# A change to a kernel

A Trainium2 kernel in raw Bass. Each change is traced through the code before it is run; then its result is given, and at the end why.

## The inputs

From the reference program:

~~~python
kernel_name = 'mk_macaron_d1_jaxref_r8_90f061'
~~~

The reference program's inputs, by name, type and shape:

~~~text
L0_attn_x: float32 [8, 1024, 128]
L0_attn_W_in: float32 [128, 772]
L0_attn_conv_w: float32 [512, 4]
L0_attn_conv_b: float32 [512]
L0_attn_dt_bias: float32 [4]
L0_attn_A_log: float32 [4]
L0_attn_D: float32 [4]
L0_attn_norm_w: float32 [256]
L0_attn_W_out: float32 [256, 128]
L0_ffn_router_w: float32 [8, 128]
L0_ffn_w_gate: float32 [8, 128, 256]
L0_ffn_w_up: float32 [8, 128, 256]
L0_ffn_w_down: float32 [8, 256, 128]
~~~

## The kernel

This version passes the check below. Parts that the changes do not touch are left out, as marked.

~~~python
import concourse.bass as bass
from concourse import mybir
from contextlib import ExitStack
P = 128
D = 128
BATCH, SEQ = 8, 1024
N = BATCH * SEQ
TILES = N // P
E = 8
H = 256
WROW = 4 * H + 4 * D
DOWN = 4 * H
LN_EPS = 1e-5
INNER = 2 * D
HEADS, HD = 4, 64
STATE = 128
# ... lines 17 to 20 left out
CT = SEQ // P
FLOOR = -110.0
SPARE = E // 2
# ... lines 24 to 34 left out
        self.index, self.first, self.tiles, self.pair, self.home = index, first, tiles, pair, home
# ... lines 36 to 39 left out
    out, first, pair = [], 0, 0
    for i, (n, home) in enumerate(zip(sizes, homes)):
        out.append(Group(i, first, n, pair, home))
        first, pair = out[-1].end, out[-1].pair_end
    return out
HOMES = (8, 16, 16, 24)
LAYER1 = groups_of((8, 16, 16, 24), (0, 1, 2, 3))
LAYER2 = groups_of((24, 16, 16, 8), (3, 1, 2, 0))
# ... lines 48 to 51 left out
    def __init__(self, eng, sem, base=0):
        self.eng, self.sem, self.base, self.n = eng, sem, base, 0
# ... lines 54 to 57 left out
def bc(ap, shape):
    return ap.broadcast_to(shape)
# ... lines 60 to 62 left out
def build(nc, io, out):
    ctx = ExitStack()
    with ctx:
        def sb(name, shape, dt=fp32):
            return ctx.enter_context(nc.sbuf_tensor(name, shape, dt))
        def sem(name):
            return ctx.enter_context(nc.semaphore(name))
# ... lines 70 to 75 left out
        x_sb = sb("x_sb", [P, TILES, D])
        xn_sb = sb("xn_sb", [P, TILES, D])
        ident = sb("ident", [P, P])
        before_bf = sb("before_bf", [P, P], bf16)
        ones_bf = sb("ones_bf", [P, P], bf16)
        upto = sb("upto", [P, P])
        after = sb("after", [P, P])
        ones = sb("ones", [P, P])
# ... lines 84 to 93 left out
        dt_bias = sb("dt_bias", [P, HEADS])
        neg_a = sb("neg_a", [P, HEADS])
        d_skip = sb("d_skip", [P, HEADS])
        SIDE = CH * SEQ + CT * ZW
        shared = sb("shared", [P, 2 * SIDE], f32r)
        w_res = shared[:, 0:E * WROW].rearrange("p (e f) -> p e f", e=E)
        w_dram = nc.dram_tensor("w_split", (E * P, WROW), fp32, kind="Internal").ap()
        xd_dram = [nc.dram_tensor(f"x_dispatched{h}", ((2 * (n + SPARE) - 1) * P, D), fp32, kind="Internal").ap()
                   for h, n in enumerate(HOMES)]
        yd_dram = [nc.dram_tensor(f"y_dispatched{h}", ((2 * (n + SPARE) - 1) * P, D), fp32, kind="Internal").ap()
                   for h, n in enumerate(HOMES)]
        def rsqrt(c, r, v, tmp):
            c(nc.vector.tensor_scalar(r.bitcast(i32), v.bitcast(i32), -0.5, float(0x5F3759DF), ALU.mult, ALU.add))
            for _ in range(3):
                c(nc.vector.tensor_tensor(tmp, r, r, ALU.mult))
                c(nc.vector.scalar_tensor_tensor(out=tmp, in0=tmp, scalar=-0.5, in1=v, op0=ALU.mult, op1=ALU.mult))
                c(nc.vector.scalar_tensor_tensor(out=r, in0=tmp, scalar=1.5, in1=r, op0=ALU.add, op1=ALU.mult))
# ... lines 111 to 116 stand in the diff
                self.st = sb("ln_stats", [P, CT, 6])
                self.mv = sb("ln_moments", [P, CT, 2])
                self.var = sb("ln_var", [P, CT])
# ... lines 120 to 125 stand in the diff
                for c in range(CT):
                    last = nc.vector.bn_aggr(self.mv[:, c, :], self.st[:, c, :])
# ... lines 128 to 143 stand in the diff
            def __init__(self, tb):
                self.w_in = tb("w_in", [D, ZW + CONV])
                self.cw = tb("conv_w_rows", [D, CONV_K, CONV])
                self.scaled = tb("w_scaled", [D, CONV])
                self.norm_w = tb("norm_w", [P, 2])
# ... lines 149 to 152 left out
            def load(self, sp):
                for to, of in ((self.w_in[:], io["W_in"]), (self.cw[:], io["conv_wT"].partition_broadcast(P)),
                               (conv_b[:], io["conv_bT"]), (w_out[:], io["W_out"].rearrange("(c p) d -> p c d", p=P)),
                               (self.norm_w[:], io["norm_wT"]), (dt_bias[:], io["dt_bias"].partition_broadcast(P)),
                               (neg_a[:], io["A_log"].partition_broadcast(P)), (d_skip[:], io["D"].partition_broadcast(P))):
# ... lines 158 to 176 left out
            def act_end(self, act):
                act.wait_ge(self.s_al, 1)
                nc.scalar.activation(neg_a[:], neg_a[:], ACT.Exp).then_inc(self.s_a, 1)
# ... lines 180 to 182 left out
        class Setup:
            def __init__(self):
                self.s_x = [sem(f"x_loaded{b}") for b in range(BATCH)]
# ... lines 186 to 202 left out
            def fill(self, sp, home):
                rows = 2 * (HOMES[home] + SPARE) * P
# ... lines 205 to 207 left out
                sp.dma_start(most, bc(zeros[:].unsqueeze(1), list(most.shape))).then_inc(self.s_fill[home], 16)
                sp.dma_start(rest, zeros[:, 0:3 * D]).then_inc(self.s_fill[home], 16)
            def high(self, act, e):
# ... lines 211 to 214 left out
                nc.scalar.activation(down[:, :, 0, :], down[:, :, 1, :].bitcast(fp32), ACT.Copy).then_inc(self.s_high, 1)
            def low(self, dve, e):
# ... lines 217 to 250 left out
        class Combine:
# ... lines 252 to 258 left out
            def wait_done(self, eng, tiles):
                eng.wait_ge(self.s_both, tiles + self.shift)
# ... lines 261 to 270 left out
            def dve(self, dve, t):
# ... lines 272 to 274 left out
                nc.vector.scalar_tensor_tensor(out=x_sb[:, t, :], in0=y[0][:], scalar=gate[:, 0, t:t + 1],
                                               in1=x_sb[:, t, :], op0=ALU.mult, op1=ALU.add).then_inc(self.s_one, 1)
                dve.wait_ge(self.s_one, n + 1)
                nc.vector.scalar_tensor_tensor(out=x_sb[:, t, :], in0=y[1][:], scalar=gate[:, 1, t:t + 1],
                                               in1=x_sb[:, t, :], op0=ALU.mult, op1=ALU.add).then_inc(self.s_both, 1)
        class Router:
            def __init__(self, tag, tb, groups):
# ... lines 282 to 307 left out
                self.s_xn = sem(f"{tag}_normed")
# ... lines 309 to 322 left out
            def stats(self, dve, c, tiles, first):
                for t in tiles:
                    last = nc.vector.bn_stats(self.st[:, t - first, :], x_sb[:, t, :])
                c(last)
            def moments(self, dve, c, first, n):
                for j in range(n):
                    last = nc.vector.bn_aggr(self.mv[:, j, :], self.st[:, j, :])
                c(last)
                self.factors(dve, c, first, n)
            def factors(self, dve, c, first, n):
                c(nc.vector.tensor_scalar(self.var[:, 0:n], self.mv[:, 0:n, 1], LN_EPS, None, ALU.add))
                need(dve, self.s_xn, first // 2)
                rsqrt(c, self.rstd[:, 0:n], self.var[:, 0:n], self.newton[:, 0:n])
                nc.vector.scalar_tensor_tensor(out=self.shift[:, 0:n], in0=self.mv[:, 0:n, 0], scalar=-1.0,
# ... lines 337 to 346 stand in the diff
                need(pe, self.s_xT, k - reused + 1)
                for j in range(2):
                    last = pe.transpose(ps[:, j * P:(j + 1) * P], xn_sb[:, 2 * k + j, :], ident[:])
                last.then_inc(self.s_tr, 1)
            def xT_copy(self, act, k, ps):
                need(act, self.s_lg, k - 3)
                act.wait_ge(self.s_tr, k + 1)
                nc.scalar.activation(self.xT[k % 4][:], ps, ACT.Copy).then_inc(self.s_xT, 1)
# ... lines 355 to 400 left out
            def bases(self, dve, c, g, ps, ps_total):
                n = g.tiles
                full = [P, n, E]
                at = self.at[:, 0:n, :]
# ... lines 405 to 417 left out
            def rows(self, dve, c, g):
                n = g.tiles
                tiles = slice(g.first, g.end)
                work, work2, at = self.work[:, 0:n, :], self.work2[:, 0:n], self.at[:, 0:n, :]
# ... lines 422 to 459 left out
        class Experts:
            def __init__(self, tag, tb, groups, router):
# ... lines 462 to 478 left out
                self.s_sg = sem(f"{tag}_silu")
# ... lines 480 to 485 left out
                self.s_y = sem(f"{tag}_out_rows")
# ... lines 487 to 490 left out
            def rows(self, dram, i):
                at = 2 * (i - self.group[i].pair) * P
                return dram[self.group[i].home][at:at + self.live(i) * P, :].rearrange("(j p) d -> p j d", p=P)
            def load(self, sp, i):
# ... lines 495 to 497 left out
                sp.dma_start(self.xr[i % XB][:, 0:self.live(i), :], self.rows(xd_dram, i)).then_inc(self.s_xr[i % XB], 16)
            def store(self, sp, i):
                sp.wait_ge(self.s_y, i + 1)
                need(sp, self.s_yo[i % 2], 16 * (i // 2))
                sp.dma_start(self.rows(yd_dram, i), self.yr[i % 2][:, 0:self.live(i), :]).then_inc(self.s_yo[i % 2], 16)
# ... lines 503 to 523 left out
            def gate_up(self, pe, i):
# ... lines 525 to 527 left out
                for u in range(self.live(i)):
                    w = self.weights(i, u)
                    to = b_gu[i % 2][:, u * 512:(u + 1) * 512]
                    high, low = self.xh[i % 3][:, u * P:(u + 1) * P], self.xl[i % 3][:, u * P:(u + 1) * P]
# ... lines 532 to 543 left out
            def down(self, pe, i):
                pe.wait_ge(self.s_hl, i + 1)
                need(pe, self.s_y, i)
                for u in range(self.live(i)):
                    w = self.weights(i, u)
                    to = b_dn[:, u * 2 * D:(u + 1) * 2 * D]
                    for c in range(2):
                        at = DOWN + c * 2 * D
# ... lines 552 to 554 left out
            def silu(self, act, i):
# ... lines 556 to 558 left out
                nc.scalar.activation(self.sg[i % 2][:, 0:n, :], b_gu[i % 2][:].rearrange("p (u f) -> p u f", u=2)[:, 0:n, 0:H],
                                     ACT.Silu).then_inc(self.s_sg, 1)
# ... lines 561 to 566 left out
            def x_high(self, act, i):
# ... lines 568 to 570 left out
                nc.scalar.activation(self.xh[i % 3][:, 0:n], b_x[:, 0:n], ACT.Copy).then_inc(self.s_xh, 1)
            def out_low(self, act, i):
# ... lines 573 to 575 left out
                nc.scalar.activation(self.yl[i % 2][:, 0:n, :], both[:, 0:n, 1, :], ACT.Copy).then_inc(self.s_ylow, 1)
            def hidden(self, dve, i):
                dve.wait_ge(self.s_sg, i + 1)
# ... lines 579 to 595 left out
            def out_rows(self, dve, i):
# ... lines 597 to 600 left out
                nc.vector.tensor_tensor(self.yr[i % 2][:, 0:n, :], both[:, 0:n, 0, :], self.yl[i % 2][:, 0:n, :], ALU.add
                                        ).then_inc(self.s_y, 1)
# ... lines 603 to 629 left out
        def mixer(tmp, r, s_w2, setup):
            def tb(name, shape, dt=fp32):
                return tmp.enter_context(nc.sbuf_tensor(name, shape, dt))
            combine = Combine(tb, 0, LAYER1)
            xTb = [tb("xT_high", [D, 4 + SEQ], f32r), tb("xT_low", [D, 4 + SEQ], f32r)]
            side = [shared[:, s * SIDE:(s + 1) * SIDE].bitcast(fp32) for s in range(2)]
            cT = [[side[s][:, k * SEQ:(k + 1) * SEQ] for k in range(CH)] for s in range(2)]
            zr = [side[s][:, CH * SEQ:].rearrange("p (c w) -> p c w", w=ZW) for s in range(2)]
            dt = [tb(f"dt{s}", [P, CT, HEADS]) for s in range(2)]
            da = [tb(f"da{s}", [P, CT, HEADS]) for s in range(2)]
# ... lines 640 to 647 stand in the diff
            mm = [tb(f"mix{i}", [P, HEADS, P]) for i in range(2)]
            xdt = [tb(f"x_dt{i}", [P, HEADS, HD]) for i in range(2)]
            xw = [tb(f"x_end{i}", [P, HEADS, HD]) for i in range(2)]
            xsd = [tb(f"x_skip{i}", [P, HEADS, HD]) for i in range(2)]
            state = tb("state", [STATE, HEADS, HD])
            y = [tb(f"y{i}", [P, HEADS, HD]) for i in range(2)]
            junk = tb("squares", [P, INNER])
            junk2 = tb("squares2", [P, D])
            yT = tb("yT", [P, INNER])
# ... lines 657 to 666 stand in the diff
            s_xl = sem("m_xT_low")
            s_cv = sem("m_conv")
            s_ce = sem("m_conv_copied")
            s_z = sem("m_z")
            s_zc = sem("m_z_copied")
# ... lines 672 to 675 left out
            s_da = sem("m_da")
            s_dm = sem("m_da_masked")
            s_xd = sem("m_x_skip")
            s_tk = sem("m_tokens_turned")
# ... lines 680 to 682 left out
            s_sg = sem("m_segments")
# ... lines 684 to 690 left out
            s_y = sem("m_y")
            s_yt = sem("m_y_turned")
            s_yc = sem("m_y_copied")
            s_o = sem("m_out")
            s_q1 = sem("m_ssq1")
# ... lines 696 to 708 stand in the diff
            SEND = [CT * g.end // CT + COUNTS + 1 for g in LAYER2[0:2]]
            FREE = TILES - 2 * CT + 5
            def turned_y(t):
                return b_up[:, INNER:] if t < FREE else b_acc[t % 2][:, 0:INNER]
            def since(t, b, stage):
                return t - (CT * (b + 1) + stage)
            def sends(t):
                for g in LAYER2[0:2]:
                    at = g.first + 2 * (t - SEND[g.index])
# ... lines 718 to 747 stand in the diff
                        for n in sends(t):
                            r.scatter(pool, GROUP_OF[n // CT], n)
                @block.sync
                def _(sp):
                    sp.wait_ge(setup.s_wst, 16 * E)
                    for half, done in ((0, TILES - CT), (1, TILES)):
                        sp.wait_ge(s_mid, done)
                        sp.wait_ge(s_y, done)
# ... lines 756 to 758 left out
                def _(pe):
                    def turn(b):
                        for h in range(2):
                            pe.wait_ge(norms.s_done, 2 * b + h + 1)
# ... lines 763 to 767 left out
                    def conv(b, g, first_tap=0, last_tap=CONV_K - 1):
# ... lines 769 to 775 left out
                        for tap in range(first_tap, last_tap + 1):
                            at = 1 + tap + 512 * h
# ... lines 778 to 782 left out
                    def zdt(b, c):
# ... lines 784 to 786 left out
                        at = 4 + P * c
                        for i, (x, w) in enumerate(((0, 0), (0, 1), (1, 0))):
                            last = pe.matmul(b_z[:, 0:ZW], xTb[x][:, at:at + P], wz[w][:], start=(i == 0), stop=(i == 2))
# ... lines 790 to 792 left out
                    def z_bank_free(pe):
                        if used[0]:
                            pe.wait_ge(s_zc, used[0])
                        if used[1]:
                            pe.wait_ge(s_q2, used[1])
# ... lines 798 to 801 left out
                    def front(t):
                        b, c = divmod(t, CT)
                        cols = slice(c * P, (c + 1) * P)
                        cs = cT[b % 2]
# ... lines 806 to 818 stand in the diff
                        pe.wait_ge(s_dm, t + 1)
                        pe.matmul(b_seg[:], after[:], dam[t % 2][:].rearrange("p h i -> p (h i)"), start=True,
                                  stop=True).then_inc(s_sg, 1)
                    def mid(t):
                        b, c = divmod(t, CT)
# ... lines 824 to 829 left out
                        if c:
                            pe.matmul(b_y[:, INNER:], cT[b % 2][3][:, c * P:(c + 1) * P],
                                      state[:].rearrange("p h d -> p (h d)"), start=True, stop=True)
                        pe.wait_ge(s_mm, t + 1)
                        for h in range(HEADS):
# ... lines 835 to 838 left out
                    def turn_y(t):
                        pe.wait_ge(s_y, t + 1)
                        if t < FREE:
                            pe.wait_ge(s_st, t + 1)
                        else:
                            pe.wait_ge(s_ce, 8 * B)
# ... lines 845 to 867 left out
                    for t in range(TILES):
                        b, c = divmod(t, CT)
                        more = b + 1 < B
# ... lines 871 to 912 left out
                def _(act):
                    def x_high(b):
                        for h in range(2):
# ... lines 916 to 919 left out
                            nc.scalar.activation(xTb[0][:, 4 + 512 * h:516 + 512 * h], b_acc[h][:], ACT.Copy).then_inc(s_xh, 1)
                    def conv_copy(b, g):
# ... lines 922 to 926 left out
                        nc.scalar.activation(cT[b % 2][k][:, 512 * h:512 * (h + 1)], b_acc[n % 2][:], ACT.Identity,
                                             bias=conv_b[:, k:k + 1]).then_inc(s_ce, 1)
                    def z_copy(b, c):
                        act.wait_ge(s_z, CT * b + c + 1)
                        nc.scalar.activation(zr[b % 2][:, c, :], b_z[:, 0:ZW], ACT.Copy).then_inc(s_zc, 1)
                    def silus(b):
# ... lines 933 to 935 left out
                        for k in (2, 3, 0, 1):
                            last = nc.scalar.activation(cT[b % 2][k][:], cT[b % 2][k][:], ACT.Silu)
                        last.then_inc(s_si, 1)
                        nc.scalar.activation(zr[b % 2][:, :, 0:INNER], zr[b % 2][:, :, 0:INNER], ACT.Silu).then_inc(s_sz, 1)
# ... lines 940 to 956 stand in the diff
                        act.wait_ge(s_yt, t + 1)
                        if t >= 1:
                            act.wait_ge(s_o, t)
                        nc.scalar.activation(yT[:], turned_y(t), ACT.Copy).then_inc(s_yc, 1)
# ... lines 961 to 964 left out
                        nc.scalar.activation(junk[:], y[t % 2][:].rearrange("p h d -> p (h d)"), ACT.Square,
                                             accum_out=ssq[t // CT % 2][:, t % CT:t % CT + 1]).then_inc(s_q1, 1)
                    def out_copy(t):
                        b, c = divmod(t, CT)
                        act.wait_ge(s_o, t + 1)
                        nc.scalar.activation(ob[b % 2][:, c, :], b_z[:, 0:D], ACT.Copy)
                        if t >= 1:
                            act.wait_ge(s_q2, t)
                        nc.scalar.activation(junk2[:], b_z[:, 0:D], ACT.Square,
                                             accum_out=ssq2[b % 2][:, c:c + 1]).then_inc(s_q2, 1)
                    x_high(0)
# ... lines 976 to 995 stand in the diff
                            y_copy(t - 1)
                        if more and c < ZSTEPS:
                            z_copy(b + 1, 2 * c)
                        for ahead, g in CONVS[c]:
                            if b + ahead < B:
# ... lines 1001 to 1003 left out
                        if more and c < ZSTEPS:
                            z_copy(b + 1, 2 * c + 1)
                        for q in range(ROUTED):
                            h = since(t, q, TURN)
                            if h in (0, 1):
                                act.wait_ge(r.s_tr, KS * q + 2 * h + 2)
# ... lines 1010 to 1022 stand in the diff
                    out_copy(TILES - 1)
                @block.vector
                def _(dve):
                    ch = Chain(dve, norms.s_chain, norms.chained)
                    rc = Chain(dve, r.s_ch)
                    def residual(t):
# ... lines 1029 to 1031 left out
                        norms.stats(ch, t)
                    def x_low(b):
                        for h in range(2):
                            dve.wait_ge(s_xh, 2 * b + h + 1)
                            cols = slice(4 + 512 * h, 516 + 512 * h)
                            nc.vector.tensor_tensor(xTb[1][:, cols], b_acc[h][:], xTb[0][:, cols].bitcast(fp32),
# ... lines 1038 to 1045 left out
                    def dt_end(b):
# ... lines 1047 to 1058 left out
                        nc.vector.tensor_scalar(da[b % 2][:], da[b % 2][:], FLOOR, None, ALU.max).then_inc(s_da, 1)
                        dve.wait_ge(s_da, b + 1)
                    def mix(t):
# ... lines 1062 to 1066 left out
                        nc.vector.tensor_tensor(gm[:], b_g[:, 0:P], upto[:], ALU.mult).then_inc(s_gm, 1)
# ... lines 1068 to 1070 left out
                        hd = [P, HEADS, HD]
                        nc.vector.tensor_tensor(xdt[i][:], tok[i][:, 0:INNER].rearrange("p (h d) -> p h d", d=HD),
                                                bc(dt[b % 2][:, c, :].unsqueeze(2), hd), ALU.mult).then_inc(s_x1, 1)
                        dve.wait_ge(s_eg, t + 1)
                        dve.wait_ge(s_gm, t + 1)
                        nc.vector.tensor_tensor(mm[i][:], seg[i][:], bc(gm[:].unsqueeze(1), [P, HEADS, P]), ALU.mult
                                                ).then_inc(s_mm, 1)
                        dve.wait_ge(s_x1, t + 1)
                        nc.vector.tensor_tensor(xw[i][:], xdt[i][:], bc(seg[i][:, :, P - 1:P], hd), ALU.mult).then_inc(s_xw, 1)
                    def after_mid(t):
                        b, c = divmod(t, CT)
                        i = t % 2
                        hd = [P, HEADS, HD]
# ... lines 1084 to 1090 stand in the diff
                        else:
                            nc.vector.tensor_copy(state[:], up).then_inc(s_st, 1)
                        if t >= 2:
                            dve.wait_ge(s_yt, t - 1)
# ... lines 1095 to 1101 stand in the diff
                            nc.vector.tensor_tensor(y[i][:], xsd[i][:], yd, ALU.add).then_inc(s_yd, 1)
                        dve.wait_ge(s_yd, t + 1)
                        dve.wait_ge(s_sz, b + 1)
# ... lines 1105 to 1126 stand in the diff
                    x_low(0)
                    for t in range(CT, 2 * CT):
                        residual(t)
                    norms.factors(dve, ch, 1)
                    x_low(1)
                    dt_raw(0)
                    dt_end(0)
                    for t in range(2 * CT, AHEAD):
                        residual(t)
                    mix(0)
                    for t in range(TILES):
                        b, c = divmod(t, CT)
                        if b + 1 < B and c == 4:
                            dt_raw(b + 1)
                        if t + 1 < TILES:
                            mix(t + 1)
                        if b + 2 < B and c == 5:
                            x_low(b + 2)
# ... lines 1145 to 1158 stand in the diff
                            for n in range(2):
# ... lines 1160 to 1167 stand in the diff
                                for k in range(2):
                                    r.choose(dve, rc, LAST_OF[q], k)
                                r.select(dve, rc, LAST_OF[q])
                            if since(t, q, COUNTS) == 0 and q in LAST_OF:
                                g = LAST_OF[q]
# ... lines 1173 to 1179 stand in the diff
        b_rx = b_r[:, 0:2 * P]
        def logits_at(g, k):
            at = R_LG + (2 * k - g.first) * E
            return b_r[:, at:at + 2 * E]
        def counts_at(g, bank=b_r):
            return bank[:, 0:g.tiles * E], bank[:, R_TOT:R_TOT + E]
        class Beside:
            def __init__(self, r, g, part, part_first, taken, start):
                self.r, self.g, self.part, self.part_first, self.taken, self.start = r, g, part, part_first, taken, start
                self.k0 = part_first // 2
                self.nk = g.end // 2 - self.k0
                self.chosen = start + self.nk
                self.placed = self.chosen + 2
                self.known = self.placed + 2
            def pe(self, pe, i):
                k = i - self.start
                if 0 <= k - 1 < self.nk:
                    self.r.logits(pe, self.k0 + k - 1, logits_at(self.g, self.k0 + k - 1), self.taken)
                if k == 0:
                    need(pe, self.r.s_lread, self.taken)
                    need(pe, self.r.s_cread, self.g.index)
                if 0 <= k < self.nk:
                    self.r.turn(pe, self.k0 + k, b_rx, 1)
                if i == self.placed:
                    self.r.counts(pe, self.g, *counts_at(self.g))
            def act(self, act, i):
                k = i - self.start
                if 0 <= k < self.nk:
                    self.r.xT_copy(act, self.k0 + k, b_rx)
                if 0 <= k + 1 < self.nk:
                    self.r.norm(act, self.k0 + k + 1, self.part, self.part_first)
            def dve(self, dve, c, i):
                if i == self.chosen:
                    n = self.g.end - self.part_first
                    at = (self.part_first - self.g.first) * E
                    self.r.take(dve, self.part_first, n, self.g.first, b_r[:, R_LG + at:R_LG + at + n * E], self.taken)
                    self.r.choose(dve, c, self.g, 0)
                if i == self.chosen + 1:
                    self.r.choose(dve, c, self.g, 1)
                    self.r.select(dve, c, self.g)
                if i == self.placed:
                    self.r.bases(dve, c, self.g, *counts_at(self.g))
                if i == self.placed + 1:
                    self.r.rows(dve, c, self.g)
                if i == self.known:
                    self.r.table(dve, c, self.g)
        def first_stage(tmp, mixer_weights, setup):
            def tb(name, shape, dt=fp32):
                return tmp.enter_context(nc.sbuf_tensor(f"f1_{name}", shape, dt))
# ... lines 1229 to 1231 left out
            beside = [Beside(r, LAYER1[2], 2, LAYER1[2].first, 2, 3), Beside(r, LAYER1[3], 3, LAYER1[3].first, 3, 18)]
# ... lines 1233 to 1246 left out
            with nc.Block() as block:
# ... lines 1248 to 1302 left out
                def _(act):
                    for g in LAYER1[0:2]:
                        for k in granules(g):
                            r.norm(act, k, g.index, g.first)
                        if g.index == 1:
                            for e in range(SOON_SPLIT):
                                setup.high(act, e)
                        for k in granules(g):
                            r.xT_copy(act, k, prologue_bank(k))
                    for e in range(SOON_SPLIT, E):
                        setup.high(act, e)
                    for i in range(-2, PAIRS + 2):
                        ex.act_step(act, i)
                        for s in beside:
                            s.act(act, i)
# ... lines 1318 to 1323 stand in the diff
                def _(dve):
                    c = Chain(dve, r.s_ch)
                    def loaded(g):
                        for b in range(g.first // CT, g.end // CT):
# ... lines 1328 to 1333 left out
                    def place(g):
                        r.bases(dve, c, g, *counts_at(g, first_banks[g.index]))
                        r.rows(dve, c, g)
# ... lines 1337 to 1352 left out
                    for i in range(-2, PAIRS + 2):
# ... lines 1354 to 1365 left out
                        if i == 14:
                            r.moments(dve, c, LAYER1[3].first, LAYER1[3].tiles)
# ... lines 1368 to 1376 left out
                    ln_chain = Chain(dve, norms.s_chain)
                    for t in range(CT):
                        norms.stats(ln_chain, t)
                    norms.factors(dve, ln_chain, 0)
                    norms.chained = ln_chain.n
                    mixer_weights.dve_end(dve)
        def last_stage(tmp, r, ex):
# ... lines 1384 to 1391 stand in the diff
            SETTLED = 5
            def combined(i):
                at, done = 0, []
                for n in range(i + 1):
                    done = []
                    if at < TILES and n >= LAYER2_END[at] + SETTLED:
                        done = [at]
                        at += 1
                return done, at
            LAYER2_END = [g.pair_end for g in LAYER2 for _ in range(g.tiles)]
            with nc.Block() as block:
                @block.sync
                def _(sp):
# ... lines 1405 to 1409 left out
                    for b in range(BATCH):
                        combine.wait_done(sp, CT * (b + 1))
                        sp.dma_start(out[b * SEQ:(b + 1) * SEQ, :].rearrange("(t p) d -> p t d", p=P),
                                     x_sb[:, CT * b:CT * b + CT, :]).then_inc(s_out, 16)
                    sp.wait_ge(s_out, 16 * BATCH)
# ... lines 1415 to 1462 left out
        with ExitStack() as tmp:
            r2 = Router("r2", lambda name, shape, dt=fp32: tmp.enter_context(nc.sbuf_tensor(f"r2_{name}", shape, dt)), LAYER2)
# ... lines 1465 to 1491 left out
~~~

## The check

Each version is built for the chip and then run in the instruction-level simulator with its race detector on. The run must end, and the outputs must be finite and agree with the reference within bounds. A version can fail by a data race, a semaphore race, a deadlock, NaN or inf, wrong values, a read of memory that it has not written, or a refusal by the build. The simulator fills memory that was never written with NaN and refuses most reads of bytes that still belong to an earlier tile.

## Change 1, to the kernel above

~~~diff
--- before.py
+++ after.py
@@ -111,6 +111,7 @@
         class Norms:
             s_factors = sem("ln_factors")
             s_done = sem("ln_done")
+            s_plus = sem("ln_residual")
             s_chain = sem("ln_chain")
             chained = 0
             def __init__(self):
@@ -120,6 +121,7 @@
                 self.tmp = sb("ln_newton", [P, CT])
                 self.rstd = sb("ln_rstd", [P, CT])
                 self.shift = sb("ln_shift", [P, CT])
+                self.more = sb("ln_rstd_and_one", [P, CT])
             def stats(self, chain, t):
                 chain(nc.vector.bn_stats(self.st[:, t % CT, :], x_sb[:, t, :]))
             def factors(self, dve, chain, b):
@@ -128,16 +130,26 @@
                 chain(last)
                 chain(nc.vector.tensor_scalar(self.var[:], self.mv[:, :, 1], LN_EPS, None, ALU.add))
                 if b:
-                    dve.wait_ge(self.s_done, 2 * b)
+                    dve.wait_ge(self.s_plus, 2 * b)
                 rsqrt(chain, self.rstd[:], self.var[:], self.tmp[:])
+                chain(nc.vector.tensor_scalar(self.more[:], self.rstd[:], 1.0, None, ALU.add))
                 nc.vector.scalar_tensor_tensor(out=self.shift[:], in0=self.mv[:, :, 0], scalar=-1.0, in1=self.rstd[:],
                                                op0=ALU.mult, op1=ALU.mult).then_inc(self.s_factors, 1)
-            def act(self, act, b, h):
-                act.wait_ge(self.s_factors, b + 1)
+            def act(self, act, b, h, rstd=None, shift=None):
+                rstd = self.rstd[:] if rstd is None else rstd
+                shift = self.shift[:] if shift is None else shift
                 for c in range(4 * h, 4 * h + 4):
                     last = nc.scalar.activation(xn_sb[:, CT * b + c, :], x_sb[:, CT * b + c, :], ACT.Identity,
-                                                bias=self.shift[:, c:c + 1], scale=self.rstd[:, c:c + 1])
+                                                bias=shift[:, c:c + 1], scale=rstd[:, c:c + 1])
                 last.then_inc(self.s_done, 1)
+            def plus(self, act, b, h, more=None, shift=None):
+                more = self.more[:] if more is None else more
+                shift = self.shift[:] if shift is None else shift
+                act.wait_ge(self.s_done, 2 * b + 2)
+                for c in range(4 * h, 4 * h + 4):
+                    last = nc.scalar.activation(x_sb[:, CT * b + c, :], x_sb[:, CT * b + c, :], ACT.Identity,
+                                                bias=shift[:, c:c + 1], scale=more[:, c:c + 1])
+                last.then_inc(self.s_plus, 1)
         norms = Norms()
         class MixerWeights:
             STEPS = CONV_K + 2
@@ -337,10 +349,12 @@
                                                in1=self.rstd[:, 0:n], op0=ALU.mult, op1=ALU.mult).then_inc(self.s_ms, 1)
             def norm(self, act, k, part, first):
                 act.wait_ge(self.s_ms, part + 1)
+                self.normed(act, k, first, self.rstd[:], self.shift[:])
+            def normed(self, act, k, first, rstd, shift):
                 for t in (2 * k, 2 * k + 1):
                     j = t - first
                     last = nc.scalar.activation(xn_sb[:, t, :], x_sb[:, t, :], ACT.Identity,
-                                                bias=self.shift[:, j:j + 1], scale=self.rstd[:, j:j + 1])
+                                                bias=shift[:, j:j + 1], scale=rstd[:, j:j + 1])
                 last.then_inc(self.s_xn, 1)
             def turn(self, pe, k, ps, reused):
                 pe.wait_ge(self.s_xn, k + 1)
@@ -640,8 +654,8 @@
             e1 = tb("softplus_e", [P, CT, HEADS])
             e2 = tb("softplus_s", [P, CT, HEADS])
             e3 = tb("softplus_q", [P, CT, HEADS])
-            tok = [tb(f"tok{i}", [P, INNER + STATE + 2 * HEADS]) for i in range(2)]
-            exs = [tb(f"chunk_decay{i}", [P, 2 * HEADS]) for i in range(3)]
+            tok = [tb(f"tok{i}", [P, INNER + STATE]) for i in range(2)]
+            exs = [tb(f"chunk_decay{i}", [P, 2, CT, HEADS]) for i in range(2)]
             dam = [tb(f"da_masked{i}", [P, HEADS, P]) for i in range(2)]
             seg = [tb(f"decay{i}", [P, HEADS, P]) for i in range(2)]
             gm = tb("g_masked", [P, P])
@@ -657,10 +671,13 @@
             ob = [tb(f"out_rows{s}", [P, CT, D]) for s in range(2)]
             ssq = [tb(f"ssq{s}", [P, CT]) for s in range(2)]
             ssq2 = [tb(f"ssq2{s}", [P, CT]) for s in range(2)]
-            tn = tb("newton", [P, CT])
-            var2 = tb("rms_var", [P, CT])
+            tn = tb("newton", [P, 3 * CT])
+            var3 = tb("factor_var", [P, 3 * CT])
+            rstd3 = tb("factor_rstd", [P, 3 * CT])
+            mv2 = tb("factor_moments", [P, 2 * CT, 2])
+            shift2 = tb("factor_shift", [P, 2 * CT])
+            rstd_one = tb("factor_rstd_and_one", [P, CT])
             stmp = tb("state_decayed", [STATE, HEADS, HD])
-            r2 = tb("r2", [P, CT])
             b_acc, b_z, b_seg, b_g, b_tok, b_y, b_up = banks[0:2], banks[2], banks[3], banks[4], banks[5], banks[6], banks[7]
             s_tr = sem("m_turned")
             s_xh = sem("m_xT_high")
@@ -696,13 +713,14 @@
             s_q2 = sem("m_ssq2")
             s_x2 = sem("m_new_x")
             s_zz = sem("m_pad")
+            s_fac = sem("m_factors")
             B = BATCH
             groups = [(k, h) for h in range(2) for k in range(CH)]
             CONVS = [[(1, 3)], [(1, 4)], [(1, 5)], [(1, 6)], [(1, 7)], [], [(2, 0), (2, 1)], [(2, 2)]]
             EARLY = (2, 0)
             ZSTEPS = CT // 2
             ROUTED = BATCH - 1
-            STATS, MOMENTS, NORM, TURN, LOGITS, CHOOSE, COUNTS = (6, 7), 8, 9, 10, 12, 14, 15
+            STATS, MOMENTS, NORM, TURN, LOGITS, CHOOSE, COUNTS = (6, 7), 9, 10, 11, 13, 14, 15
             LAST_OF = {g.end // CT - 1: g for g in LAYER2}
             GROUP_OF = [g for g in LAYER2 for _ in range(g.tiles // CT)]
             KS = CT // 2
@@ -718,30 +736,21 @@
                     if g.first <= at < g.end:
                         return range(at, at + 2)
                 return range(0)
-            AHEAD = 2 * CT + 4
+            AHEAD = 2 * CT + 6
             with nc.Block() as block:
                 @block.gpsimd
                 def _(pool):
                     nc.gpsimd.memset(xTb[0][:, 0:4].bitcast(fp32), 0.0).then_inc(s_zz, 1)
                     nc.gpsimd.memset(xTb[1][:, 0:4].bitcast(fp32), 0.0).then_inc(s_zz, 1)
-                    def mask(t):
-                        b, c = divmod(t, CT)
-                        pool.wait_ge(s_da, b + 1)
-                        if t >= 2:
-                            pool.wait_ge(s_sg, t - 1)
-                        nc.gpsimd.tensor_tensor(dam[t % 2][:], bc(da[b % 2][:, c, :].unsqueeze(2), [P, HEADS, P]),
-                                                bc(upto[:].unsqueeze(1), [P, HEADS, P]), ALU.mult).then_inc(s_dm, 1)
                     def skip(t):
                         pool.wait_ge(s_tc, t + 1)
                         if t >= 2:
                             pool.wait_ge(s_y, t - 1)
                         nc.gpsimd.tensor_tensor(xsd[t % 2][:], tok[t % 2][:, 0:INNER].rearrange("p (h d) -> p h d", d=HD),
                                                 bc(d_skip[:].unsqueeze(2), [P, HEADS, HD]), ALU.mult).then_inc(s_xd, 1)
-                    mask(0)
                     skip(0)
                     for t in range(TILES):
                         if t + 1 < TILES:
-                            mask(t + 1)
                             skip(t + 1)
                         if SOON <= t + AHEAD + 2 < TILES:
                             combine.pool(pool, t + AHEAD + 2)
@@ -806,13 +815,15 @@
                         pe.wait_ge(s_si, b + 1)
                         if t >= 1:
                             pe.wait_ge(s_eg, t)
+                        pe.wait_ge(s_da, b + 1)
                         for j, k in enumerate((0, 1, 2)):
-                            pe.transpose(b_tok[:, j * P:(j + 1) * P], cs[k][:, cols], ident[:])
-                        pe.wait_ge(s_da, b + 1)
-                        at = INNER + STATE
-                        pe.matmul(b_tok[:, at:at + HEADS], upto[:], da[b % 2][:, c, :], start=True, stop=True)
-                        pe.matmul(b_tok[:, at + HEADS:at + 2 * HEADS], ones[:], da[b % 2][:, c, :], start=True,
-                                  stop=True).then_inc(s_tk, 1)
+                            last = pe.transpose(b_tok[:, j * P:(j + 1) * P], cs[k][:, cols], ident[:])
+                        if c == 0:
+                            every = da[b % 2][:].rearrange("p c h -> p (c h)")
+                            at, n = INNER + STATE, CT * HEADS
+                            pe.matmul(b_tok[:, at:at + n], upto[:], every, start=True, stop=True)
+                            last = pe.matmul(b_tok[:, at + n:at + 2 * n], ones[:], every, start=True, stop=True)
+                        last.then_inc(s_tk, 1)
                         g_bank_free(pe)
                         pe.matmul(b_g[:, 0:P], cs[2][:, cols], cs[3][:, cols], start=True, stop=True).then_inc(s_g, 1)
                         g_read[0] = (s_gm, t + 1)
@@ -940,17 +951,28 @@
                     def dt_exp(b):
                         act.wait_ge(s_d0, b + 1)
                         nc.scalar.activation(e2[:], e1[:], ACT.Exp, scale=-1.0).then_inc(s_d1, 1)
+                    def mask(t):
+                        b, c = divmod(t, CT)
+                        act.wait_ge(s_da, b + 1)
+                        if t >= 2:
+                            act.wait_ge(s_sg, t - 1)
+                        for h in range(HEADS):
+                            last = nc.scalar.activation(dam[t % 2][:, h, :], upto[:], ACT.Copy, scale=da[b % 2][:, c, h:h + 1])
+                        last.then_inc(s_dm, 1)
                     def front(t):
                         i = t % 2
+                        b, c = divmod(t, CT)
                         act.wait_ge(s_tk, t + 1)
                         if t >= 2:
                             act.wait_ge(s_mid, t - 1)
                             act.wait_ge(s_xd, t - 1)
                         n = INNER + STATE
                         nc.scalar.activation(tok[i][:, 0:n], b_tok[:, 0:n], ACT.Copy).then_inc(s_tc, 1)
-                        if t >= 3:
-                            act.wait_ge(s_y, t - 2)
-                        nc.scalar.activation(exs[t % 3][:], b_tok[:, n:n + 2 * HEADS], ACT.Exp)
+                        if c == 0:
+                            if b >= 2:
+                                act.wait_ge(s_y, CT * (b - 1))
+                            nc.scalar.activation(exs[b % 2][:].rearrange("p k c h -> p (k c h)"),
+                                                 b_tok[:, n:n + 2 * CT * HEADS], ACT.Exp)
                         act.wait_ge(s_sg, t + 1)
                         nc.scalar.activation(seg[i][:].rearrange("p h i -> p (h i)"), b_seg[:], ACT.Exp).then_inc(s_eg, 1)
                     def y_copy(t):
@@ -976,20 +998,29 @@
                     for g in range(8):
                         conv_copy(0, g)
                         z_copy(0, g)
+                        if g in (2, 3):
+                            norms.plus(act, 0, g - 2)
                         if g in (4, 5):
+                            act.wait_ge(norms.s_factors, 2)
                             norms.act(act, 1, g - 4)
                     x_high(1)
                     dt_exp(0)
                     silus(0)
+                    mask(0)
+                    mask(1)
                     conv_copy(1, 0)
                     conv_copy(1, 1)
                     front(0)
+                    for h in range(2):
+                        norms.plus(act, 1, h)
                     conv_copy(1, 2)
                     for t in range(TILES):
                         b, c = divmod(t, CT)
                         more = b + 1 < B
                         if t + 1 < TILES:
                             front(t + 1)
+                        if t + 2 < TILES:
+                            mask(t + 2)
                         if b + 2 < B and c == 5:
                             x_high(b + 2)
                         if t >= 1:
@@ -1010,13 +1041,16 @@
                                 for n in range(2):
                                     r.xT_copy(act, KS * q + 2 * h + n, b_g[:, n * 2 * P:(n + 1) * 2 * P])
                             if since(t, q, NORM) == 0:
+                                act.wait_ge(s_fac, q + 3)
                                 for n in range(KS):
-                                    r.norm(act, KS * q + n, q, CT * q)
+                                    r.normed(act, KS * q + n, CT * q, rstd3[:, 2 * CT:], shift2[:, CT:])
                         if more and c == 4:
                             dt_exp(b + 1)
-                        if b + 2 < B and c == 4:
-                            norms.act(act, b + 2, 0)
-                            norms.act(act, b + 2, 1)
+                        if b + 2 < B and c in (3, 4):
+                            act.wait_ge(s_fac, b + 1)
+                            norms.act(act, b + 2, c - 3, rstd3[:, CT:2 * CT], shift2[:, 0:CT])
+                        if b + 2 < B and c in (6, 7):
+                            norms.plus(act, b + 2, c - 6, rstd_one[:], shift2[:, 0:CT])
                         if more and c == 5:
                             silus(b + 1)
                     y_copy(TILES - 1)
@@ -1084,7 +1118,7 @@
                         up = b_up[:, 0:INNER].rearrange("p (h d) -> p h d", d=HD)
                         yd, yo = (b_y[:, n * INNER:(n + 1) * INNER].rearrange("p (h d) -> p h d", d=HD) for n in range(2))
                         if c:
-                            ch(nc.vector.tensor_tensor(stmp[:], state[:], bc(exs[t % 3][:, HEADS:].unsqueeze(2), hd), ALU.mult))
+                            ch(nc.vector.tensor_tensor(stmp[:], state[:], bc(exs[b % 2][:, 1, c, :].unsqueeze(2), hd), ALU.mult))
                         dve.wait_ge(s_mid, t + 1)
                         if c:
                             nc.vector.tensor_tensor(state[:], stmp[:], up, ALU.add).then_inc(s_st, 1)
@@ -1095,7 +1129,7 @@
                             dve.wait_ge(s_q1, t - 1)
                         dve.wait_ge(s_xd, t + 1)
                         if c:
-                            ch(nc.vector.tensor_tensor(y[i][:], yo, bc(exs[t % 3][:, 0:HEADS].unsqueeze(2), hd), ALU.mult))
+                            ch(nc.vector.tensor_tensor(y[i][:], yo, bc(exs[b % 2][:, 0, c, :].unsqueeze(2), hd), ALU.mult))
                             ch(nc.vector.tensor_tensor(y[i][:], y[i][:], xsd[i][:], ALU.add))
                             nc.vector.tensor_tensor(y[i][:], y[i][:], yd, ALU.add).then_inc(s_yd, 1)
                         else:
@@ -1105,22 +1139,40 @@
                         nc.vector.tensor_tensor(y[i][:], y[i][:], zr[b % 2][:, c, 0:INNER].rearrange("p (h d) -> p h d", d=HD),
                                                 ALU.mult).then_inc(s_y, 1)
                         dve.wait_ge(s_st, t + 1)
-                    def finish_scale(b):
-                        s = b % 2
-                        dve.wait_ge(s_q2, CT * b + CT)
-                        ch(nc.vector.tensor_scalar(var2[:], ssq[s][:], 1.0 / INNER, LN_EPS, ALU.mult, ALU.add))
-                        ch(nc.vector.tensor_scalar(tn[:], ssq2[s][:], 1.0 / D, None, ALU.mult))
-                        ch(nc.vector.scalar_tensor_tensor(out=var2[:], in0=var2[:], scalar=LN_EPS, in1=tn[:],
-                                                          op0=ALU.mult, op1=ALU.add))
-                        rsqrt(ch, r2[:], var2[:], tn[:])
-                    def add_normed(b):
-                        dve.wait_ge(norms.s_done, 2 * b + 2)
-                        rows = slice(CT * b, CT * b + CT)
-                        ch(nc.vector.tensor_tensor(x_sb[:, rows, :], x_sb[:, rows, :], xn_sb[:, rows, :], ALU.add))
+                    def factors(b):
+                        s = (b - 1) % 2
+                        low, high = (0 if b else CT), (2 * CT if b < 2 else 3 * CT)
+                        if b == B:
+                            high = CT
+                        if b:
+                            dve.wait_ge(s_q2, CT * b)
+                            ch(nc.vector.tensor_scalar(var3[:, 0:CT], ssq[s][:], 1.0 / INNER, LN_EPS, ALU.mult, ALU.add))
+                            ch(nc.vector.tensor_scalar(tn[:, 0:CT], ssq2[s][:], 1.0 / D, None, ALU.mult))
+                            ch(nc.vector.scalar_tensor_tensor(out=var3[:, 0:CT], in0=var3[:, 0:CT], scalar=LN_EPS,
+                                                              in1=tn[:, 0:CT], op0=ALU.mult, op1=ALU.add))
+                        if b + 2 < B:
+                            dve.wait_ge(norms.s_plus, 2 * b + 4)
+                            for c in range(CT):
+                                last = nc.vector.bn_aggr(mv2[:, c, :], norms.st[:, c, :])
+                            ch(last)
+                        if 2 <= b < B:
+                            dve.wait_ge(r.s_xn, KS * (b - 2))
+                            for c in range(CT):
+                                last = nc.vector.bn_aggr(mv2[:, CT + c, :], r.st[:, c, :])
+                            ch(last)
+                        if b < B:
+                            ch(nc.vector.tensor_scalar(var3[:, CT:high], mv2[:, 0:high - CT, 1], LN_EPS, None, ALU.add))
+                        rsqrt(ch, rstd3[:, low:high], var3[:, low:high], tn[:, low:high])
+                        if b + 2 < B:
+                            ch(nc.vector.tensor_scalar(rstd_one[:], rstd3[:, CT:2 * CT], 1.0, None, ALU.add))
+                        if b < B:
+                            nc.vector.scalar_tensor_tensor(out=shift2[:, 0:high - CT], in0=mv2[:, 0:high - CT, 0], scalar=-1.0,
+                                                           in1=rstd3[:, CT:high], op0=ALU.mult, op1=ALU.mult).then_inc(s_fac, 1)
                     def finish_rows(b):
+                        dve.wait_ge(norms.s_plus, 2 * b + 2)
                         for c in range(CT):
                             last = nc.vector.scalar_tensor_tensor(out=x_sb[:, CT * b + c, :], in0=ob[b % 2][:, c, :],
-                                                                  scalar=r2[:, c:c + 1], in1=x_sb[:, CT * b + c, :],
+                                                                  scalar=rstd3[:, c:c + 1], in1=x_sb[:, CT * b + c, :],
                                                                   op0=ALU.mult, op1=ALU.add)
                         last.then_inc(s_x2, 1)
                         dve.wait_ge(s_x2, b + 1)
@@ -1145,14 +1197,10 @@
                         after_mid(t)
                         if t + AHEAD < TILES:
                             residual(t + AHEAD)
-                        if c == 6:
-                            add_normed(b)
-                        if b >= 1 and c == 1:
-                            finish_scale(b - 1)
+                        if c == 1:
+                            factors(b)
                         if b >= 1 and c == 2:
                             finish_rows(b - 1)
-                        if b + 2 < B and c == 3:
-                            norms.factors(dve, ch, b + 2)
                         if b + 1 < B and c == 5:
                             dt_end(b + 1)
                         for q in range(ROUTED):
@@ -1160,8 +1208,6 @@
                                 if since(t, q, STATS[n]) == 0:
                                     at = CT * q + 4 * n
                                     r.stats(dve, rc, range(at, at + 4), CT * q)
-                            if since(t, q, MOMENTS) == 0:
-                                r.moments(dve, rc, CT * q, CT)
                             if since(t, q, LOGITS) == 0:
                                 r.take(dve, CT * q, CT, GROUP_OF[q].first, b_g[:, 0:CT * E], q)
                             if since(t, q, CHOOSE) == 0 and q in LAST_OF:
@@ -1173,7 +1219,7 @@
                                 r.bases(dve, rc, g, b_g[:, 0:g.tiles * E], b_g[:, 384:384 + E])
                                 r.rows(dve, rc, g)
                                 r.table(dve, rc, g)
-                    finish_scale(B - 1)
+                    factors(B)
                     finish_rows(B - 1)
                     r.chained = rc.n
         R_LG, R_TOT = 2 * P, 2 * P + MOST * E
@@ -1318,6 +1364,7 @@
                         if i == SIGMOID:
                             r.sigmoid(act)
                     mixer_weights.act_end(act)
+                    act.wait_ge(norms.s_factors, 1)
                     for h in range(2):
                         norms.act(act, 0, h)
                 @block.vector
@@ -1384,8 +1431,8 @@
             combine = Combine(lambda name, shape, dt=fp32: tmp.enter_context(nc.sbuf_tensor(f"f2_{name}", shape, dt)), 1, LAYER2)
             s_out = sem("out_stored")
             last = LAYER2[3]
-            beside = [Beside(r, LAYER2[2], BATCH - 2, CT * (BATCH - 2), BATCH - 2, 2),
-                      Beside(r, last, BATCH - 1, last.first, BATCH - 1, 10)]
+            beside = [Beside(r, LAYER2[2], 0, CT * (BATCH - 2), BATCH - 2, 2),
+                      Beside(r, last, 1, last.first, BATCH - 1, 10)]
             SIGMOID = beside[1].known
             GATES = SIGMOID + 1
             LAG = 8
~~~

### Trace

1. The hunks in order.
- Norms: new semaphore `s_plus` and tile `more`; `factors` waits on `s_plus`; `act` loses its wait and takes factor tiles; new `plus` rewrites x_sb.
- Router: `norm` is split, with `normed` taking rstd and shift.
- Mixer tiles: `tok` is 8 columns narrower; `exs` becomes two [P,2,CT,HEADS]; `var3`, `rstd3`, `mv2`, `shift2`, `rstd_one` arrive; `r2`, `var2` go; semaphore `s_fac`.
- Constants: MOMENTS 9, NORM 10, TURN 11, LOGITS 13; AHEAD 22.
- Pool loses `mask`. PE `front` does the decay matmuls once per batch. ACT gains `mask`, `plus` and `s_fac` waits.
- DVE: `factors(b)` replaces `finish_scale`, `norms.factors` and the router moments; `add_normed` goes.
- First stage: explicit `s_factors` wait. Last stage: Beside parts 6, 7 become 0, 1.

2. Arithmetic of `plus`. It computes x*(rstd+1)+shift with shift = -mean*rstd, which is x plus its normed value, what `add_normed` added. Could it overwrite x before xn is taken? `act.wait_ge(self.s_done, 2 * b + 2)` requires both halves of the normed pass to complete first. Each batch gets one `plus` pair: 0 at g 2, 3; 1 after `front(0)`; b+2 at c 6, 7 for b 0..5. The increments come in batch order and reach 16.

3. Prologue cycle? DVE: `x_low(0)`, residuals 8..15, then `norms.factors(dve, ch, 1)` waits `s_plus` 2. ACT issues those two at g=2 and g=3, with `s_done` 2 supplied by the first stage, and only at g=4 waits `s_factors` 2. ACT's conv copies before that need `x_low(0)`, which DVE has already issued. No cycle there. The wait also protects `shift` and `more`, which batch 0's `plus` reads; batch 1's copies are never rewritten.

4. `mask` on ACT. `mask(0)` waits `s_da` 1 from `dt_end(0)`; that needs `x_high(1)` and `dt_exp(0)`, both issued earlier on ACT. In the loop, `mask(t+2)` at t=6 is tile 8 and waits `s_da` 2, from `dt_end(1)` at DVE t=5. Could DVE t=5 be stuck on ACT at t=6? Its `mix(6)` wants `s_eg` 7, from `front(6)` at ACT t=5; `dt_exp(1)` ran at t=4, `x_high(2)` at t=5; `s_q1` t-1 = 4 is the square of tile 3, from `y_copy(3)` at ACT t=4. All are ahead of the mask.

5. Operands of the mask: out [P,P] slice of `dam`, in `upto`, scale a [P,1] fp32 pointer `da[:, c, h:h+1]`. The Trainium skill (ScalarE: Activation LUTs) states that an ACTIVATE computes func(scale*in+bias) and that scale may be a per-partition pointer. The product equals the removed Pool product. Reuse of `dam[t % 2]`: `act.wait_ge(s_sg, t - 1)` covers seg matmul t-2. One `s_dm` increment per tile, as PE expects. The `da` half is rewritten from the next-but-one batch's c=4 onward; mask 8b+7 ran at ACT iteration 8b+5, and DVE has waited on later `s_eg` values of that FIFO engine.

6. PE `front`, c=0: columns 384..415 and 416..447, inside the 512 of a bank; the rhs is [P,32] in (c h) order. `exs` is filled through (k c h), so `[:, 1, c, :]` is the total and `[:, 0, c, :]` the running sum, shape [P,4]. Batch b reuses the buffer of b-2: last reader is tile 8(b-1)-1, and `act.wait_ge(s_y, CT * (b - 1))` closes it. PE overwrites b_tok after `s_eg` t, which follows the exs read in ACT's order. Reads at c>=1 come after `mix` waited on `s_eg`. Nothing still reads `tok` columns past 384 in the printed lines.

7. Batch counts of `factors(b)` at t=8b+1. Residual precedes it: b=0 has tiles 16..21 before the loop and 22, 23 at t=0, 1. b=1: `residual(31)` at t=9. b=5: tile 63 at t=41. So norms.st holds exactly batch b+2, and the next residual writes after `ch(last)`. Router batch q=b-2: `finish_rows(q)` at 8(q+1)+2, stats at +6 and +7, aggregate at +9. Right.
Slices: b=0 uses 8:16; b=1 0:16; b=2..7 0:24; b=8 0:8. `var3` is written for each of them. At b=6, 7 the middle slice recomputes old moments, finite.

8. Does b=6 race, since it skips the `s_plus` wait yet writes `shift2[:, 0:CT]` and rstd3's middle? The last reader is `plus(7)` at ACT t=46, 47. At DVE t=49, `mix(50)` has already waited `s_eg` 51, issued by ACT at t=49. The skill's PSUM page states that the ScalarE queue is strict FIFO, so those reads are finished. For b<=5 `dve.wait_ge(norms.s_plus, 2 * b + 4)` closes it; the router part is held by `r.s_xn` at 4(b-2).

9. `s_fac` cycles. After `factors(b)` it is b+1. ACT c=3 waits b+1; NORM of q is t=8(q+2)+2 and waits q+3. DVE needs `s_q2` 8b, the square of tile 8b-1; the call site of `out_copy` in the loop is left out. The removed `finish_scale(b-1)` took the same count at the same t, but ACT now waits on its result, so that square must be issued before ACT's iteration 8b+2 reaches NORM. The final `out_copy(TILES - 1)` straight after `y_copy(TILES - 1)` shows a lag of one tile, which fits. `rstd_one` is written before the shift2 increment with a chain wait between.

10. q=5: NORM t=58, TURN 59 and 60, LOGITS 61: all inside. ACT norms at 10 and copies at 11, so `s_xn` precedes PE's turns. COUNTS and `sends` are unchanged. q=6: stats at t=62, 63; its moments never ran in the mixer even with 8 (t=64). So `s_ms` was 6 before the last stage and is now 0; parts 0 and 1 wait 1 and 2. `need(dve, self.s_xn, first // 2)` asks 24 at first=48, and six batches give 24.

11. AHEAD 22 makes the first tile that Pool's loop tests under `SOON <= t + AHEAD + 2` 24 instead of 22. If SOON were 22 or 23, some tile would go ungathered. SOON's definition and `residual`'s body are left out; nothing printed shows a gap, and no gather precedes the loop in the mixer's Pool queue, so tiles below SOON are settled elsewhere. Left open.

12. `finish_rows` waits `s_plus` 2b+2 and reads rstd3[:, 0:8], written one tile earlier; next rewritten a batch later after its `s_x2` wait. SBUF grows by under 1 KiB per partition; the total cannot be formed.

13. Weighing: no printed line fails. The riskiest access is ACT's rewrite of x_sb and the factor tiles shared between DVE and ACT; `dve.wait_ge(norms.s_plus, 2 * b + 4)` and, at b=6, the `s_eg` order close it. What remains is the unseen SOON (a hang) and space. The forecast is a pass.

Verdict before the run: it passes the check (chance of passing: 77 in 100).

### Result

The version passed the check. It also gave the right result on a Trainium2 chip.

## Why change 1 passed

A near version deadlocked:

~~~text
DeadlockException: Deadlock detected!
simulate(): machine quiescent with 7 timeline(s) still parked — deadlock:
  Core 0: ACT waits for DVE, DVE waits for ACT.
  Core 0: ACT is stuck at I-27754 (Activation, kernel.py:356): r2_moments (Sem177) is 1 and must be >= 7. DVE I-28827 (TensorScalarPtr, kernel.py:348) would add 1, but comes 70 instructions after I-28715, where DVE is stuck. What has yet to be added would bring it only to 2.
[cut]
~~~

From that version to this one:

~~~diff
--- before.py
+++ after.py
@@ -1432,6 +1432,6 @@
             s_out = sem("out_stored")
             last = LAYER2[3]
-            beside = [Beside(r, LAYER2[2], BATCH - 2, CT * (BATCH - 2), BATCH - 2, 2),
-                      Beside(r, last, BATCH - 1, last.first, BATCH - 1, 10)]
+            beside = [Beside(r, LAYER2[2], 0, CT * (BATCH - 2), BATCH - 2, 2),
+                      Beside(r, last, 1, last.first, BATCH - 1, 10)]
             SIGMOID = beside[1].known
             GATES = SIGMOID + 1
~~~

The place most easily broken is the count on `s_ms`. The diff removes `r.moments(dve, rc, CT * q, CT)` from the mixer loop. `moments` ends in `factors`, whose last instruction adds 1 to `s_ms`. With `MOMENTS` at 8 it ran for q = 0 to 5 (q = 6 would need t = 64), so the last stage used to start with six increments. The mixer's new factors come from `factors(b)`, which adds to `s_fac` instead.

`norm` in the last stage still executes `act.wait_ge(self.s_ms, part + 1)`. The near version kept part `BATCH - 2`, so it asked for 7. Its message shows exactly that: `r2_moments` "is 1 and must be >= 7", and what is left "would bring it only to 2". DVE and ACT then wait on each other.

This version passes parts 0 and 1, so the waits are 1 and 2, which the two remaining increments meet. In the kernel before the change the six mixer increments made parts 6 and 7 right. The deciding rule comes from the code, and the message confirms it: a wait must not exceed the increments already made on its semaphore plus those still to come. The declaration of `s_ms` is left out, but by the hunk headers kernel.py:348 in the message is the `scalar_tensor_tensor` in `factors` that ends in `.then_inc(self.s_ms, 1)`, and kernel.py:356 is the activation in `normed` that follows the wait in `norm`, so `r2_moments` is `s_ms`.

The trace in hindsight. The forecast was right. Step 10 decided it: `s_ms` was 6 before the last stage and is now 0, and parts 0 and 1 wait for 1 and 2.

Step 5 is false where it says the `da` half is rewritten "from the next-but-one batch's c=4 onward". Batch b+2's `dt_raw` and `dt_end` run while t is in batch b+1, at c = 4 and 5. The order it relies on still holds, since mask 8b+7 is issued at ACT iteration 8b+5.

Step 9 guessed `out_copy`'s lag from its final call, and step 11 left SOON open; both rest on left-out lines. The pass shows that neither breaks the kernel, and that the space left unsummed in step 12 fits.

To carry over. When a change removes calls that increment a semaphore, recount every later wait on it, including waits in another stage whose threshold is passed in as an argument such as `part`.
